# A change to a kernel

A Trainium2 kernel in raw Bass. Each change is traced through the code before it is run; then its result is given, and at the end why.

## The inputs

From the reference program:

~~~python
kernel_name = 'mk_xattn_ffn_d1_seqx_r8_98c636'
~~~

The reference program's inputs, by name, type and shape:

~~~text
x: float32 [4, 256, 128]
ctx_2048: float32 [4, 512, 256]
L0_xattn_Wq: float32 [128, 1024]
L0_xattn_Wkv: float32 [256, 2048]
L0_xattn_null_kv: float32 [2, 64]
L0_xattn_Wout: float32 [1024, 128]
L0_xattn_ln_scale: float32 [128]
L0_xattn_ln_bias: float32 [128]
L0_ffn_ln1_w: float32 [128]
L0_ffn_ln2_w: float32 [128]
L0_ffn_wq: float32 [128, 128]
L0_ffn_wk: float32 [128, 64]
L0_ffn_wv: float32 [128, 64]
L0_ffn_wo: float32 [128, 128]
L0_ffn_router_w: float32 [128, 8]
L0_ffn_w_gate: float32 [8, 128, 448]
L0_ffn_w_up: float32 [8, 128, 448]
L0_ffn_w_down: float32 [8, 448, 128]
~~~

## The kernel

This version passes the check below. Parts that the changes do not touch are left out, as marked.

~~~python
from contextlib import ExitStack
import concourse.bass as bass
from concourse import mybir
F32 = mybir.dt.float32
F32R = mybir.dt.float32r
BF16 = mybir.dt.bfloat16
U32 = mybir.dt.uint32
ALU = mybir.AluOpType
ACT = mybir.ActivationFunctionType
AX_X = mybir.AxisListType.X
P = 128
BANK = 512
B, N, D = 4, 256, 128
TOK = B * N
TT = TOK // P
QT = N // P
# ... lines 17 to 21 left out
X_SCALE = DH ** -0.5
PROJ = 5
FH, KV, HD = 16, 8, 8
REP = FH // KV
F_SCALE = float(HD) ** -0.5
E, HID = 8, 448
# ... lines 28 to 33 stand in the diff
def in_tiles(dram):
# ... lines 35 to 58 stand in the diff
            return ctx.enter_context(nc.sbuf_tensor(name, shape, dt))
        def sem(name):
            return ctx.enter_context(nc.semaphore(name))
# ... lines 62 to 68 left out
        w0 = sb("w0", [P, H])
        xn = sb("xn", [P, TT, D])
# ... lines 71 to 84 stand in the diff
        block = ctx.enter_context(nc.Block())
        @block.sync
        def _(sp):
            sp.dma_start(k.x[:, :, :], in_tiles(dram["x"])).then_inc(x_in, 16)
            sp.dma_start(k.ident[:, :], dram["identity"]).then_inc(const_in, 16)
            for c in range(CT):
                sp.dma_start(wkv_raw[:, c, :], dram["L0_xattn_Wkv"][c * P:(c + 1) * P, :]).then_inc(wkv_in, 16)
            for half in range(2):
                sp.dma_start(wout_raw[half * DH:(half + 1) * DH, :, :],
                             dram["L0_xattn_Wout"].rearrange("(h r) d -> r h d", h=H)).then_inc(wout_in, 16)
        @block.scalar
        def _(act):
            act.dma_start(nk_row[:, :], dram["L0_xattn_null_kv"][0, :].partition_broadcast(P)).then_inc(null_in, 16)
            act.dma_start(nv_col[:, :], dram["L0_xattn_null_kv"][1, :].rearrange("(d o) -> d o", o=1)).then_inc(null_in, 16)
# ... lines 99 to 107 stand in the diff
            for i in range(2):
                last = act.activation(xnT[:, i * BANK:(i + 1) * BANK], pT[i][:, :], ACT.Copy)
            last.then_inc(xnT_ready, 1)
            act.wait_ge(xnT_ready, 1)
            act.activation(k.xnT_hi[:, :], xnT[:, :], ACT.Copy).then_inc(xnT_hi, 1)
            act.wait_ge(wkv_in, 32)
            act.activation(k.wkv_hi[:, :, :], wkv_raw[:, :, :], ACT.Copy).then_inc(wkv_hi_s, 1)
            act.wait_ge(wout_in, 32)
            act.activation(k.wout_hi[:, :, :], wout_raw[:, :, :], ACT.Copy).then_inc(wout_hi_s, 1)
            act.wait_ge(u_ps, 1)
# ... lines 118 to 127 stand in the diff
            pool.tensor_tensor(k.wout_lo[:, :, :], wout_raw[:, :, :], f(k.wout_hi[:, :, :]), ALU.subtract)
# ... lines 129 to 136 stand in the diff
            dve.tensor_copy(diagonal, nv_col[:, :].broadcast_to([DH, H])).then_inc(diag_set, 1)
            dve.wait_ge(wq_in, 32)
            dve.tensor_tensor(nk_wq[:, :, :], wq_raw[:, :, 0, :], nk_row[:, :].unsqueeze(1).broadcast_to([P, H, DH]),
                              ALU.mult).then_inc(w0_mul, 1)
            dve.wait_ge(w0_mul, 1)
            dve.tensor_reduce(w0[:, :], nk_wq[:, :, :], AX_X, ALU.add).then_inc(w0_ready, 1)
            dve.wait_ge(xnT_hi, 1)
            dve.tensor_tensor(k.xnT_lo[:, :], xnT[:, :], f(k.xnT_hi[:, :]), ALU.subtract)
            dve.wait_ge(s0_ps, 1)
            dve.tensor_scalar(k.s0n[:, :, :], pS0[:, :, :], -X_SCALE, None, ALU.mult)
            dve.wait_ge(wkv_hi_s, 1)
            dve.tensor_tensor(k.wkv_lo[:, :, :], wkv_raw[:, :, :], f(k.wkv_hi[:, :, :]), ALU.subtract)
            dve.wait_ge(u_hi_s, 1)
            dve.tensor_tensor(k.u_lo[:, :], pU[:, :], f(k.u_hi[:, :]), ALU.subtract)
        @block.tensor
        def _(pe):
            pe.wait_ge(xn_ready, 1)
            pe.wait_ge(const_in, 16)
            for t in range(TT):
                last = pe.transpose(pT[t // 4][:, (t % 4) * P:(t % 4 + 1) * P], xn[:, t, :], k.ident[:, :])
                if t % 4 == 3:
                    last.then_inc(xnT_ps, 1)
            pe.wait_ge(w0_ready, 1)
            pe.wait_ge(xnT_ready, 1)
            for t in range(TT):
                last = pe.matmul(pS0[:, t, :], xnT[:, t * P:(t + 1) * P], w0[:, :], start=True, stop=True)
            last.then_inc(s0_ps, 1)
            pe.wait_ge(diag_set, 1)
            pe.wait_ge(wout_in, 32)
            for h in range(H):
                last = pe.matmul(pU[:, :], nv_diag[:, h, :], wout_raw[0:DH, h, :], start=h == 0, stop=h == H - 1)
            last.then_inc(u_ps, 1)
def cross_attention(nc, k, dram):
    with ExitStack() as ctx:
        def sb(name, shape, dt=F32):
            return ctx.enter_context(nc.sbuf_tensor(name, shape, dt))
        def sem(name):
            return ctx.enter_context(nc.semaphore(name))
        def bank(name):
            return ctx.enter_context(nc.psum_tensor(name, [P, BANK], F32))
# ... lines 177 to 181 left out
        neg_max, bias, d0, e0, row_sum, total, rinv = (
# ... lines 183 to 187 left out
        pT_hi, pT_lo = (sb(f"pT_{s}", [P, 2, KT, N], F32R) for s in ("hi", "lo"))
        o_hi, o_lo = (sb(f"o_{s}", [P, 2, N], F32R) for s in ("hi", "lo"))
# ... lines 190 to 196 stand in the diff
        p_exp, e0_s, total_s, rinv_s, p0_s, p0_batch_s, p_norm_s = (
            sem(n) for n in ("p_exp", "e0_s", "total_s", "rinv_s", "p0_s", "p0_batch_s", "p_norm_s"))
        t_ps, t_hi_s, t_lo_s = sem("t_ps"), sem("t_hi_s"), sem("t_lo_s")
        o_ps, o_hi_s, o_lo_s, wout_ps = sem("o_ps"), sem("o_hi_s"), sem("o_lo_s"), sem("wout_ps")
        p0_ps, p0_hi_s, p0_lo_s, y_ps, y_out = (sem(n) for n in ("p0_ps", "p0_hi_s", "p0_lo_s", "y_ps", "y_out"))
# ... lines 202 to 205 left out
        AT = {2: [10], 3: [11], 4: [12], 5: [13], 6: [14], 7: [15], 8: [16, 17], 9: [NU, NU + 1], 10: [NU + 2],
              11: [NU + 3], 12: [NU + 4], 13: [NU + 5], 14: [NU + 6], 15: [NU + 7], 16: [None, NU + 8], 17: [NU + 9]}
        FIRST_AT = {-4: [3, 4], -3: [5, 6], -2: [7, 8], -1: [9]}
        BEFORE = [0, 1, 2]
        def units(h, place, last_batch):
            at = (FIRST_AT if h < 2 else AT).get(h, [])[place:place + 1]
# ... lines 212 to 214 left out
        block = ctx.enter_context(nc.Block())
        @block.sync
# ... lines 217 to 225 stand in the diff
                out = unit_bank(u)
                if u >= 10:
# ... lines 228 to 411 left out
        def _(dve):
# ... lines 413 to 433 left out
            def null_score(b, h, t, n=1):
                tiles = k.s0n[:, bass.ds((b + h // H) * QT + t, n), h % H:h % H + 1]
                return tiles.rearrange("p t h -> p (t h)")
            def maxima(b, h):
                at = b * H * QT + QT * h + 1
# ... lines 439 to 499 left out
        def _(pool):
            def normalise_probs(b, h):
                pool.wait_ge(p_exp, b * H * QT + QT * (h + 1))
                pool.wait_ge(e0_s, b * H + h + 1)
                pool.tensor_tensor(total[:, h % H, :], row_sum[:, h % H, :], e0[:, h % H, :], ALU.add).then_inc(total_s, 1)
                if h >= 2:
                    pool.wait_ge(t_ps, b * 2 * H + 2 * (h - 1))
                pool.wait_ge(rinv_s, b * H + h + 1)
                pool.tensor_tensor(p0[:, bass.ds((b + h // H) * QT, QT), h % H:h % H + 1].rearrange("p t h -> p (t h)"),
                                   e0[:, h % H, :], rinv[:, h % H, :], ALU.mult).then_inc(p0_s, 1)
# ... lines 510 to 515 stand in the diff
                for h in BODY:
                    normalise_probs(b, h)
            for h in range(2, H):
                normalise_probs(B - 1, h)
def stage_helpers(nc, ctx):
    def sb(name, shape, dt=F32):
        return ctx.enter_context(nc.sbuf_tensor(name, shape, dt))
    def sem(name):
        return ctx.enter_context(nc.semaphore(name))
    def bank(name, shape=(P, BANK)):
        return ctx.enter_context(nc.psum_tensor(name, list(shape), F32))
# ... lines 527 to 657 stand in the diff
        STACK = 4 * HD
        GROUPS = FH * STACK // P
        VW = 2 * HD + 1
        q_quad = sb("q_quad", [P, 2, QT, FH, 4, HD], F32R)
        k_quad = sb("k_quad", [P, 2, QT, FH, 4, HD], F32R)
        v_all, v_pair = sb("v_all", [P, TT, KV, VW], F32R), sb("v_pair", [P, QT, KV, VW], F32R)
# ... lines 664 to 678 left out
        quad_hi, quad_lo, qkT_ps, qT_all_s, kT_all_s, v_hi_s, v_lo_s, group_s, v_s = (
# ... lines 680 to 684 left out
        block = ctx.enter_context(nc.Block())
# ... lines 686 to 691 left out
        def key_heads(b):
            return k.rk[:, b * QT:(b + 1) * QT, :, :].rearrange("p t g d -> p (t g) d").unsqueeze(2)\
                .broadcast_to([P, QT * KV, REP, HD])
        @block.sync
        def _(sp):
            sp.dma_start(mask_f[:, :], dram["causal"]).then_inc(mask_in, 16)
# ... lines 698 to 704 stand in the diff
                last.then_inc(group_s, 1)
            def values(b, half):
                heads = slice(half * KV // 2, (half + 1) * KV // 2)
                pool.tensor_tensor(v_pair[:, :, heads, :], f(v_all[:, bass.ds(b * QT, QT), heads, :]),
                                   ones.unsqueeze(2).unsqueeze(3).broadcast_to([P, QT, KV // 2, VW]), ALU.mult).then_inc(v_s, 1)
# ... lines 710 to 727 left out
        def _(pe):
            def features_first(b, u):
                src = q_quad if u < 2 else k_quad
# ... lines 731 to 783 left out
            def tokens_first(b, last_batch):
                pe.wait_ge(o_s, (b + 1) * KV)
                pe.wait_ge(t_lo_s, (b + 1) * 2 * KV + (0 if last_batch else 1))
                for t in range(QT):
                    for p in range(KV):
                        for j in range(REP):
                            at = (REP * p + j) * VW
# ... lines 791 to 820 left out
        def _(act):
# ... lines 822 to 835 left out
            def exponentials(b, p):
# ... lines 837 to 839 left out
                for j in range(REP):
                    for t in range(QT):
                        n = (t + 1) * P
                        last = act.activation(p_raw[:, p % 4, j, t, 0:n], s_bank[(p % 2) * REP + j][:, t * N:t * N + n], ACT.Exp,
                                              bias=neg_max[:, t, REP * (p % KV) + j:REP * (p % KV) + j + 1])
# ... lines 845 to 857 left out
            def steps(b, which, last_batch=False):
                end = KV if last_batch else which.stop + 2
                for p in which:
# ... lines 861 to 864 left out
                    if p == KV + 1 < end:
                        probs_head(b, p)
# ... lines 867 to 874 stand in the diff
                    quad_heads(b + 1)
                queries_first(b)
            act.wait_ge(mask_in, 16)
            act.activation(mask[:, :], mask_f[:, :], ACT.Copy).then_inc(consts_s, 1)
# ... lines 879 to 884 left out
        def _(dve):
# ... lines 886 to 932 left out
            def steps(b, which, last_batch=False):
                end = KV if last_batch else which.stop + 2
                for p in which:
# ... lines 936 to 941 left out
                    if 0 <= p - 1 < end and p % 2 == 0:
# ... lines 943 to 949 stand in the diff
                keys_first(b)
# ... lines 951 to 953 left out
            steps(B - 1, BODY, True)
# ... lines 955 to 964 stand in the diff
        topn = sb("topn", [P, TT, 2])
        pT = [bank(f"p_aoT{i}") for i in range(2)]
# ... lines 967 to 1018 stand in the diff
            def link(ins):
# ... lines 1020 to 1045 stand in the diff
            link(dve.tensor_tensor(probs[:, :, :], expd[:, :, :], wide(lrec[:, :]), ALU.mult))
            for t in range(TT):
# ... lines 1048 to 1051 left out
            link(last)
            dve.tensor_copy(top_at_f[:, :, :], top_at[:, :, 0:2])
# ... lines 1054 to 1060 stand in the diff
            link(dve.tensor_tensor(k.weights[:, :, :], pick[:, :, :], pick2[:, :, :], ALU.add))
def fetch_pair(sp, k, dram, g):
    for which, name in enumerate(("L0_ffn_w_gate", "L0_ffn_w_up")):
        sp.dma_start(k.gu_raw[:, which, :, :], dram[name][bass.ds(2 * g, 2), :, :].rearrange("e d m -> d e m"))\
            .then_inc(k.raw_in, 16)
    rows = dram["L0_ffn_w_down"].rearrange("(g e) m d -> g (e m) d", e=2)
    sp.dma_start(k.dn_raw[:, :, :], rows[bass.ds(g, 1), :, :].rearrange("g (s r) d -> r (g s) d", r=P)).then_inc(k.raw_in, 16)
def split_pair(pool, k, g, slot, free=None):
# ... lines 1069 to 1075 stand in the diff
    pool.wait_ge(k.hi_made, g + 1)
    pool.tensor_tensor(k.gu_lo[:, slot, :, :], k.gu_raw[:, :, :, :].rearrange("p a e m -> p a (e m)"),
                       f(k.gu_hi[:, slot, :, :]), ALU.subtract)
    pool.tensor_tensor(k.dn_lo[:, slot, :, :], k.dn_raw[:, :, :], f(k.dn_hi[:, slot, :, :]), ALU.subtract)\
        .then_inc(k.split_s, 1)
def experts(nc, k, dram, out):
    with ExitStack() as ctx:
        sb, sem, bank = stage_helpers(nc, ctx)
# ... lines 1084 to 1100 left out
        block = ctx.enter_context(nc.Block())
# ... lines 1102 to 1104 left out
        def _(sp):
            with sp.Fori(1, PAIRS) as g:
                sp.wait_ge(k.split_s, g)
                fetch_pair(sp, k, dram, g)
            for c in range(CH):
                sp.wait_ge(res_s[c], 1)
                sp.dma_start(in_tiles(out)[:, 4 * c:4 * c + 4, :], res[:, 4 * c:4 * c + 4, :]).then_inc(out_s, 16)
            sp.wait_ge(out_s, CH * 16)
        @block.gpsimd
        def _(pool):
            split_pair(pool, k, 1, 1)
            with pool.Fori(1, PAIRS // 2) as g:
                for slot in range(2):
                    split_pair(pool, k, g * 2 + slot, slot, (down_ps, (g * 2 + slot - 1) * U))
        @block.tensor
        def _(pe):
# ... lines 1121 to 1140 left out
            with pe.Fori(0, PAIRS // 2) as g:
                def gate_up(n):
                    slot, c, s = where(n)
# ... lines 1144 to 1173 left out
        def _(act):
# ... lines 1175 to 1199 left out
        def _(dve):
# ... lines 1201 to 1207 left out
            with dve.Fori(0, PAIRS // 2) as g:
                def weigh(n):
                    slot, c, s = where(n)
# ... lines 1211 to 1240 left out
def build(nc, dram, out):
    k = Kernel()
# ... lines 1243 to 1250 stand in the diff
            k.wq_hi, k.wq_lo = (sw(f"wq_{s}", [P, H, 2, DH]) for s in ("hi", "lo"))
            k.wkv_hi, k.wkv_lo = (sw(f"wkv_{s}", [P, CT, 2 * INNER]) for s in ("hi", "lo"))
            k.wout_hi, k.wout_lo = (sw(f"wout_{s}", [P, H, D]) for s in ("hi", "lo"))
            k.xnT_hi, k.xnT_lo = (sw(f"xnT_{s}", [P, TOK]) for s in ("hi", "lo"))
            k.u_hi, k.u_lo = (sw(f"u_{s}", [H, D]) for s in ("hi", "lo"))
# ... lines 1256 to 1272 stand in the diff
    import numpy as np
    angle = np.arange(N, dtype=np.float32)[:, None] * (1.0 / 10000.0 ** (np.arange(0, HD, 2, dtype=np.float32) / HD)).astype(np.float32)
    cos, sin = np.cos(angle), np.sin(angle)
# ... lines 1276 to 1283 left out
def kernel(**inputs):
# ... lines 1285 to 1289 left out
    dram = {name: nc.dram_tensor(f"in_{name}", a.shape, mybir.dt.from_np(a.dtype), kind="ExternalInput").ap()
# ... lines 1291 to 1295 left out
~~~

## The check

Each version is built for the chip and then run in the instruction-level simulator with its race detector on. The run must end, and the outputs must be finite and agree with the reference within bounds. A version can fail by a data race, a semaphore race, a deadlock, NaN or inf, wrong values, a read of memory that it has not written, or a refusal by the build. The simulator fills memory that was never written with NaN and refuses most reads of bytes that still belong to an earlier tile.

## Change 1, to the kernel above

~~~diff
--- before.py
+++ after.py
@@ -28,6 +28,7 @@
 PAIRS = E // 2
 SLABS = 2 * HID // P
 CH = TOK // BANK
+LN_EPS, RMS_EPS = 1e-5, 1e-6
 MASKED = -1e30
 def f(ap):
     return ap.bitcast(F32)
@@ -35,24 +36,14 @@
     return dram.rearrange("b (t p) d -> p (b t) d", p=P)
 class Kernel:
     pass
-def layer_stats(dve, sems, src, stats, mean_var, tiles=TT):
-    for t in range(tiles):
-        last = dve.bn_stats(stats[:, t, :], src[:, t, :])
-    last.then_inc(sems["stats"], 1)
-    dve.wait_ge(sems["stats"], 1)
-    for t in range(tiles):
+def token_stats(dve, tiles, src, stats, mean_var, done, aggregated):
+    for t in tiles:
+        last = dve.bn_stats(stats[:, t, :], src(t))
+    last.then_inc(done, 1)
+    dve.wait_ge(done, aggregated - 1)
+    for t in tiles:
         last = dve.bn_aggr(mean_var[:, t, :], stats[:, t, :])
-    last.then_inc(sems["var"], 1)
-def normalise(dve, sems, src, mean_var, std, rstd, dst, tiles=TT):
-    dve.wait_ge(sems["std"], 1)
-    dve.reciprocal(rstd[:, 0:tiles], std[:, 0:tiles]).then_inc(sems["rstd"], 1)
-    dve.wait_ge(sems["rstd"], 1)
-    for t in range(tiles):
-        last = dve.tensor_scalar(dst[:, t, :], src[:, t, :], mean_var[:, t, 0:1], rstd[:, t:t + 1],
-                                 ALU.subtract, ALU.mult)
-    return last
-def norm_sems(sem, name):
-    return {k: sem(f"{name}_{k}") for k in ("stats", "var", "std", "rstd")}
+    last.then_inc(done, 1)
 def load_and_split(nc, k, dram):
     with ExitStack() as ctx:
         def sb(name, shape, dt=F32):
@@ -71,14 +62,14 @@
         xnT = sb("xnT", [P, TOK])
         stats = sb("stats1", [P, TT, 6])
         mean_var = sb("mean_var1", [P, TT, 2])
-        std, rstd = sb("std1", [P, TT]), sb("rstd1", [P, TT])
+        shifted, rstd = sb("shifted1", [P, TT]), sb("rstd1", [P, TT])
         pT = [ctx.enter_context(nc.psum_tensor(f"p_xnT{i}", [P, BANK], F32)) for i in range(2)]
         pS0 = ctx.enter_context(nc.psum_tensor("p_s0", [P, TT, H], F32))
         pU = ctx.enter_context(nc.psum_tensor("p_u", [H, D], F32))
         x_in, wq_in, wkv_in = sem("x_in"), sem("wq_in"), sem("wkv_in")
         wout_in, null_in, const_in = sem("wout_in"), sem("null_in"), sem("const_in")
-        eps_set, diag_zero, diag_set = sem("eps_set"), sem("diag_zero"), sem("diag_set")
-        norm = norm_sems(sem, "ln1")
+        diag_zero, diag_set = sem("diag_zero"), sem("diag_set")
+        x_var, x_shifted, x_rstd = sem("x_var"), sem("x_shifted"), sem("x_rstd")
         xn_ready, xnT_ps, xnT_ready, xnT_hi = sem("xn_ready"), sem("xnT_ps"), sem("xnT_ready"), sem("xnT_hi_s")
         w0_mul, w0_ready, s0_ps, u_ps, u_hi_s = sem("w0_mul"), sem("w0_ready"), sem("s0_ps"), sem("u_ps"), sem("u_hi_s")
         wq_hi_s, wkv_hi_s, wout_hi_s = sem("wq_hi_s"), sem("wkv_hi_s"), sem("wout_hi_s")
@@ -99,9 +90,6 @@
             for half in range(2):
                 act.dma_start(wq_raw[:, :, half, :],
                               dram["L0_xattn_Wq"].rearrange("c (h d) -> c h d", h=H)).then_inc(wq_in, 16)
-            act.wait_ge(norm["var"], 1)
-            act.wait_ge(eps_set, 1)
-            act.activation(std[:, :], mean_var[:, :, 1], ACT.Sqrt, bias=k.eps[:, 0:1]).then_inc(norm["std"], 1)
             act.wait_ge(wq_in, 32)
             act.activation(k.wq_hi[:, :, :, :], wq_raw[:, :, :, :], ACT.Copy).then_inc(wq_hi_s, 1)
             act.wait_ge(xnT_ps, 2)
@@ -118,10 +106,13 @@
             act.activation(k.u_hi[:, :], pU[:, :], ACT.Copy).then_inc(u_hi_s, 1)
         @block.gpsimd
         def _(pool):
-            for i, eps in enumerate((1e-5, 1e-6, 1.0)):
-                last = pool.memset(k.eps[:, i:i + 1], eps)
-            last.then_inc(eps_set, 1)
+            pool.memset(k.one[:, :], 1.0)
+            pool.memset(k.inv_root[:, :], -0.5)
             pool.memset(nv_diag[:, :, :], 0.0).then_inc(diag_zero, 1)
+            pool.wait_ge(x_var, 2)
+            pool.tensor_scalar(shifted[:, :], mean_var[:, :, 1], LN_EPS, 1.0, ALU.add, ALU.mult).then_inc(x_shifted, 1)
+            pool.wait_ge(x_shifted, 1)
+            pool.tensor_tensor(rstd[:, :], shifted[:, :], k.inv_root[:, :].broadcast_to([P, TT]), ALU.pow).then_inc(x_rstd, 1)
             pool.wait_ge(wq_hi_s, 1)
             pool.tensor_tensor(k.wq_lo[:, :, :, :], wq_raw[:, :, :, :], f(k.wq_hi[:, :, :, :]), ALU.subtract)
             pool.wait_ge(wout_hi_s, 1)
@@ -129,8 +120,12 @@
         @block.vector
         def _(dve):
             dve.wait_ge(x_in, 16)
-            layer_stats(dve, norm, k.x, stats, mean_var)
-            normalise(dve, norm, k.x, mean_var, std, rstd, xn).then_inc(xn_ready, 1)
+            token_stats(dve, range(TT), lambda t: k.x[:, t, :], stats, mean_var, x_var, 2)
+            dve.wait_ge(x_rstd, 1)
+            for t in range(TT):
+                last = dve.tensor_scalar(xn[:, t, :], k.x[:, t, :], mean_var[:, t, 0:1], rstd[:, t:t + 1],
+                                         ALU.subtract, ALU.mult)
+            last.then_inc(xn_ready, 1)
             dve.wait_ge(null_in, 32)
             dve.wait_ge(diag_zero, 1)
             diagonal = nv_diag[:, :, :].rearrange("p a b -> p (a b)")[:, 0:H * H:H + 1]
@@ -190,7 +185,7 @@
         banks = [bank(f"bank{i}") for i in range(8)]
         s_bank, t_bank, y_bank, proj_bank = banks[0:2], banks[2:4], banks[6], banks[7]
         q_bank, o_bank = banks[4][:, 0:N], banks[5][:, 0:N]
-        ctx_in = sem("ctx_in")
+        ctx_in, bias_in, w_in, tables_in = sem("ctx_in"), sem("bias_in"), sem("w_in"), sem("tables_in")
         proj_ps, proj_hi, proj_lo = sem("proj_ps"), sem("proj_hi"), sem("proj_lo")
         q_ps, q_hi_s, q_lo_s = sem("q_ps"), sem("q_hi_s"), sem("q_lo_s")
         s_ps, max_s, bias_s, d0_s = (sem(n) for n in ("s_ps", "max_s", "bias_s", "d0_s"))
@@ -217,9 +212,23 @@
         def _(sp):
             context = dram["ctx_2048"].rearrange("b (t p) c -> p b t c", p=P)
             sp.dma_start(ctx_raw[:, :, :], context[:, 0, :, :]).then_inc(ctx_in, 16)
+            sp.dma_start(k.bias_row[:, :], dram["L0_xattn_ln_bias"].partition_broadcast(P)).then_inc(bias_in, 16)
+            at = 0
+            for name, heads in (("L0_ffn_wq", FH), ("L0_ffn_wk", KV), ("L0_ffn_wv", KV)):
+                sp.dma_start(k.wqkv[:, at:at + heads, :], dram[name].rearrange("c (h d) -> c h d", d=HD)).then_inc(w_in, 16)
+                at += heads
+            sp.dma_start(k.ln1_col[:, :], dram["L0_ffn_ln1_w"].rearrange("(d o) -> d o", o=1)).then_inc(w_in, 16)
+            sp.dma_start(k.scale_row[:, :], dram["L0_xattn_ln_scale"].partition_broadcast(P)).then_inc(tables_in, 16)
+            for table, name in ((k.cos, "rope_cos"), (k.sin, "rope_sin")):
+                sp.dma_start(table[:, :, :], dram[name].rearrange("(t p) d -> p t d", p=P)).then_inc(tables_in, 16)
+            sp.dma_start(k.wo[:, :], dram["L0_ffn_wo"]).then_inc(tables_in, 16)
+            sp.dma_start(k.router[:, :], dram["L0_ffn_router_w"]).then_inc(tables_in, 16)
+            sp.dma_start(k.ln2_row[:, :], dram["L0_ffn_ln2_w"].partition_broadcast(P)).then_inc(tables_in, 16)
+            sp.dma_start(k.iota[:, :], dram["expert_ids"].partition_broadcast(P)).then_inc(tables_in, 16)
             with sp.Fori(0, B - 1) as b:
                 sp.wait_ge(proj_ps, b * NU + CT)
                 sp.dma_start(ctx_raw[:, :, :], context[:, bass.ds(b + 1, 1), :, :].rearrange("p b t c -> p (b t) c")).then_inc(ctx_in, 16)
+            sp.wait_ge(tables_in, 7 * 16)
         @block.tensor
         def _(pe):
             def unit(b, u):
@@ -510,6 +519,11 @@
                 for t in range(QT):
                     pool.tensor_scalar(p_norm[:, h % 2, t, :], p_raw[:, h % 2, t, :], rinv[:, h % H, t:t + 1], 1.0,
                                        ALU.mult, ALU.mult).then_inc(p_norm_s, 1)
+            pool.wait_ge(bias_in, 16)
+            pool.tensor_tensor(k.x[:, :, :], k.x[:, :, :], over_tiles(k.bias_row), ALU.add)
+            pool.wait_ge(w_in, 4 * 16)
+            pool.tensor_tensor(k.wqkv[:, :, :], k.wqkv[:, :, :], k.ln1_col[:, :].unsqueeze(2).broadcast_to([P, FH + 2 * KV, HD]),
+                               ALU.mult)
             for h in range(2):
                 normalise_probs(0, h)
             with pool.Fori(0, B - 1) as b:
@@ -527,131 +541,122 @@
     return sb, sem, bank
 def over_tiles(row, tiles=TT):
     return row[:, :].unsqueeze(1).broadcast_to([P, tiles, D])
-def over_width(col, tiles=TT):
-    return col[:, 0:tiles].unsqueeze(2).broadcast_to([P, tiles, D])
 def residual_and_projections(nc, k, dram):
     with ExitStack() as ctx:
         sb, sem, bank = stage_helpers(nc, ctx)
-        scale_row, bias_row, ln1_row = sb("scale_row", [P, D]), sb("bias_row", [P, D]), sb("ln1_row", [P, D])
-        wqkv = sb("wqkv", [P, FH + 2 * KV, HD])
-        cos, sin = sb("cos", [P, QT, HD]), sb("sin", [P, QT, HD])
-        x_bias, yn, h, sq = (sb(n, [P, TT, D]) for n in ("x_bias", "yn", "h_rms", "sq"))
+        yn, h = sb("yn", [P, TT, D]), sb("h_rms", [P, TT, D])
         hT = sb("hT", [P, TOK])
-        stats, mean_var = sb("stats3", [P, TT, 6]), sb("mean_var3", [P, TT, 2])
-        std, rstd = sb("std3", [P, TT]), sb("rstd3", [P, TT])
-        sum_sq, rms, rrms = sb("sum_sq", [P, TT]), sb("rms", [P, TT]), sb("rrms", [P, TT])
-        qkv = sb("qkv", [P, TT, FH + 2 * KV, HD])
+        stats_y, stats_x = sb("stats_y", [P, TT, 6]), sb("stats_x", [P, TT, 6])
+        mv_y, mv_x = sb("mv_y", [P, TT, 2]), sb("mv_x", [P, TT, 2])
+        rstd_y, rstd_x, square, var_z, rms_z, to_h = (
+            sb(n, [P, TT]) for n in ("rstd_y", "rstd_x", "square", "var_z", "rms_z", "to_h"))
         turned = sb("turned", [P, TT, FH + KV, HD])
         pY = [bank(f"p_y{i}", (P, 4, D)) for i in range(2)]
         pH = [bank(f"p_h{i}") for i in range(2)]
         pQ = [bank(f"p_qkv{i}", (P, 2, FH + 2 * KV, HD)) for i in range(4)]
-        rows_in, w_in, rope_in = sem("rows_in"), sem("w_in"), sem("rope_in")
-        x_bias_s, y_ps, y_var, y_std, x1_var, x1_std, sq_s, rms_s = (
-            sem(n) for n in ("x_bias_s", "y_ps3", "y_var", "y_std", "x1_var", "x1_std", "sq_s", "rms_s"))
-        h_s, hT_ps, hT_s, qkv_ps, qkv_s, step = (
-            sem(n) for n in ("h_s", "hT_ps", "hT_s", "qkv_ps", "qkv_s", "dve_step3"))
+        y_ps, y_var, y_rstd, yn_s, x1_s, x1_var, to_h_s, pool_step = (
+            sem(n) for n in ("y_ps3", "y_var", "y_rstd", "yn_s", "x1_s", "x1_var", "to_h_s", "pool_step3"))
+        h_s, hT_ps, hT_s, qkv_ps, qkv_s = (sem(n) for n in ("h_s", "hT_ps", "hT_s", "qkv_ps", "qkv_s"))
+        turned_s = [sem(f"turned_{e}") for e in ("dve", "pool")]
+        cos_s = [sem(f"cos_{e}") for e in ("dve", "pool")]
         block = ctx.enter_context(nc.Block())
-        @block.sync
-        def _(sp):
-            sp.dma_start(scale_row[:, :], dram["L0_xattn_ln_scale"].partition_broadcast(P)).then_inc(rows_in, 16)
-            sp.dma_start(bias_row[:, :], dram["L0_xattn_ln_bias"].partition_broadcast(P)).then_inc(rows_in, 16)
-            sp.dma_start(ln1_row[:, :], dram["L0_ffn_ln1_w"].partition_broadcast(P)).then_inc(rows_in, 16)
-            at = 0
-            for name, heads in (("L0_ffn_wq", FH), ("L0_ffn_wk", KV), ("L0_ffn_wv", KV)):
-                sp.dma_start(wqkv[:, at:at + heads, :], dram[name].rearrange("c (h d) -> c h d", d=HD)).then_inc(w_in, 16)
-                at += heads
-            for table, name in ((cos, "rope_cos"), (sin, "rope_sin")):
-                sp.dma_start(table[:, :, :], dram[name].rearrange("(t p) d -> p t d", p=P)).then_inc(rope_in, 16)
+        def half(i):
+            return range(4 * i, 4 * i + 4)
+        def rotate(engine, which, i, heads, dst):
+            n = heads.stop - heads.start
+            engine.wait_ge(qkv_s, 2 * i + 2)
+            for par in range(QT):
+                tiles = slice(4 * i + par, 4 * i + 4, QT)
+                src, out = k.qkv[:, tiles, heads, :], turned[:, tiles, heads, :]
+                sin_b = k.sin[:, par, :].unsqueeze(1).unsqueeze(1)
+                for a, b in ((0, HD // 2), (HD // 2, 0)):
+                    last = engine.tensor_tensor(out[:, :, :, a:a + HD // 2], src[:, :, :, b:b + HD // 2],
+                                                sin_b[:, :, :, a:a + HD // 2].broadcast_to([P, 2, n, HD // 2]), ALU.mult)
+            last.then_inc(turned_s[which], 1)
+            engine.wait_ge(turned_s[which], i + 1)
+            for par in range(QT):
+                src = k.qkv[:, 4 * i + par:4 * i + 4:QT, heads, :]
+                last = engine.tensor_tensor(src, src, k.cos[:, par, :].unsqueeze(1).unsqueeze(1).broadcast_to([P, 2, n, HD]), ALU.mult)
+            last.then_inc(cos_s[which], 1)
+            engine.wait_ge(cos_s[which], i + 1)
+            tiles = slice(4 * i, 4 * i + 4)
+            engine.tensor_tensor(dst[:, tiles, :, :], k.qkv[:, tiles, heads, :], turned[:, tiles, heads, :], ALU.add)
         @block.gpsimd
         def _(pool):
-            pool.wait_ge(rows_in, 48)
-            pool.tensor_tensor(x_bias[:, :, :], k.x[:, :, :], over_tiles(bias_row), ALU.add).then_inc(x_bias_s, 1)
+            count = [0]
+            def link(ins):
+                count[0] += 1
+                ins.then_inc(pool_step, 1)
+                pool.wait_ge(pool_step, count[0])
+            def inverse_root(dst, src, eps):
+                link(pool.tensor_scalar(dst, src, eps, 1.0, ALU.add, ALU.mult))
+                return pool.tensor_tensor(dst, dst, k.inv_root[:, :].broadcast_to([P, TT // 2]), ALU.pow)
+            for i in range(2):
+                t = slice(4 * i, 4 * i + 4)
+                pool.wait_ge(y_var, 2 * i + 2)
+                inverse_root(rstd_y[:, t], mv_y[:, t, 1], RMS_EPS).then_inc(y_rstd, 1)
+            for i in range(2):
+                t = slice(4 * i, 4 * i + 4)
+                pool.wait_ge(x1_var, 2 * i + 2)
+                link(inverse_root(rstd_x[:, t], mv_x[:, t, 1], LN_EPS))
+                link(pool.tensor_tensor(square[:, t], rstd_x[:, t], rstd_x[:, t], ALU.mult))
+                link(pool.tensor_tensor(var_z[:, t], square[:, t], mv_x[:, t, 1], ALU.mult))
+                link(inverse_root(rms_z[:, t], var_z[:, t], RMS_EPS))
+                pool.tensor_tensor(to_h[:, t], rms_z[:, t], rstd_x[:, t], ALU.mult).then_inc(to_h_s, 1)
+            for t in range(TT):
+                pool.tensor_scalar(k.z[:, t, :], k.x1[:, t, :], mv_x[:, t, 0:1], rstd_x[:, t:t + 1], ALU.subtract, ALU.mult)
+            for i in range(2):
+                rotate(pool, 1, i, slice(FH, FH + KV), k.rk)
         @block.scalar
         def _(act):
-            act.wait_ge(y_var, 1)
-            act.activation(std[:, :], mean_var[:, :, 1], ACT.Sqrt, bias=k.eps[:, 1:2]).then_inc(y_std, 1)
-            act.wait_ge(x1_var, 1)
-            act.activation(std[:, :], mean_var[:, :, 1], ACT.Sqrt, bias=k.eps[:, 0:1]).then_inc(x1_std, 1)
-            act.wait_ge(sq_s, 1)
-            act.activation(rms[:, :], sum_sq[:, :], ACT.Sqrt, bias=k.eps[:, 1:2], scale=1.0 / D).then_inc(rms_s, 1)
             for i in range(2):
                 act.wait_ge(hT_ps, i + 1)
                 act.activation(hT[:, i * BANK:(i + 1) * BANK], pH[i][:, :], ACT.Copy).then_inc(hT_s, 1)
             for i in range(4):
                 act.wait_ge(qkv_ps, i + 1)
-                act.activation(qkv[:, 2 * i:2 * i + 2, :, :], pQ[i][:, :, :, :], ACT.Copy).then_inc(qkv_s, 1)
+                act.activation(k.qkv[:, 2 * i:2 * i + 2, :, :], pQ[i][:, :, :, :], ACT.Copy).then_inc(qkv_s, 1)
         @block.tensor
         def _(pe):
             for t in range(TT):
                 last = pe.transpose(pY[t // 4][:, t % 4, :], k.yT[:, t * P:(t + 1) * P], k.ident[:, :])
-            last.then_inc(y_ps, 1)
-            pe.wait_ge(h_s, 1)
-            for t in range(TT):
-                last = pe.transpose(pH[t // 4][:, (t % 4) * P:(t % 4 + 1) * P], h[:, t, :], k.ident[:, :])
                 if t % 4 == 3:
-                    last.then_inc(hT_ps, 1)
-            pe.wait_ge(w_in, 48)
+                    last.then_inc(y_ps, 1)
+            for i in range(2):
+                pe.wait_ge(h_s, i + 1)
+                for t in half(i):
+                    last = pe.transpose(pH[i][:, (t % 4) * P:(t % 4 + 1) * P], h[:, t, :], k.ident[:, :])
+                last.then_inc(hT_ps, 1)
             for t in range(TT):
                 if t % 4 == 0:
                     pe.wait_ge(hT_s, t // 4 + 1)
-                last = pe.matmul(pQ[t // 2][:, t % 2, :, :], hT[:, t * P:(t + 1) * P], wqkv[:, :, :], start=True, stop=True)
+                last = pe.matmul(pQ[t // 2][:, t % 2, :, :], hT[:, t * P:(t + 1) * P], k.wqkv[:, :, :], start=True, stop=True)
                 if t % 2:
                     last.then_inc(qkv_ps, 1)
         @block.vector
         def _(dve):
-            count = [0]
-            def link(ins):
-                count[0] += 1
-                ins.then_inc(step, 1)
-                dve.wait_ge(step, count[0])
-            def stats_of(tile):
-                for t in range(TT):
-                    last = dve.bn_stats(stats[:, t, :], tile(t))
-                link(last)
-                for t in range(TT):
-                    last = dve.bn_aggr(mean_var[:, t, :], stats[:, t, :])
-                return last
-            def normalised(dst, tile):
-                link(dve.reciprocal(rstd[:, :], std[:, :]))
-                for t in range(TT):
-                    last = dve.tensor_scalar(dst[:, t, :], tile(t), mean_var[:, t, 0:1], rstd[:, t:t + 1],
-                                             ALU.subtract, ALU.mult)
-                link(last)
-            dve.wait_ge(y_ps, 1)
-            stats_of(lambda t: pY[t // 4][:, t % 4, :]).then_inc(y_var, 1)
-            dve.wait_ge(y_std, 1)
-            normalised(yn, lambda t: pY[t // 4][:, t % 4, :])
-            dve.wait_ge(rows_in, 48)
-            link(dve.tensor_tensor(yn[:, :, :], yn[:, :, :], over_tiles(scale_row), ALU.mult))
-            dve.wait_ge(x_bias_s, 1)
-            link(dve.tensor_tensor(k.x1[:, :, :], yn[:, :, :], x_bias[:, :, :], ALU.add))
-            stats_of(lambda t: k.x1[:, t, :]).then_inc(x1_var, 1)
-            dve.wait_ge(x1_std, 1)
-            normalised(k.z, lambda t: k.x1[:, t, :])
-            link(dve.tensor_tensor(sq[:, :, :], k.z[:, :, :], k.z[:, :, :], ALU.mult))
-            dve.tensor_reduce(sum_sq[:, :], sq[:, :, :], AX_X, ALU.add).then_inc(sq_s, 1)
-            dve.wait_ge(rms_s, 1)
-            link(dve.reciprocal(rrms[:, :], rms[:, :]))
-            link(dve.tensor_tensor(sq[:, :, :], k.z[:, :, :], over_width(rrms), ALU.mult))
-            dve.tensor_tensor(h[:, :, :], sq[:, :, :], over_tiles(ln1_row), ALU.mult).then_inc(h_s, 1)
-            dve.wait_ge(qkv_s, 4)
-            dve.wait_ge(rope_in, 32)
-            NQK = FH + KV
-            for par in range(QT):
-                src, dst = qkv[:, par::QT, 0:NQK, :], turned[:, par::QT, :, :]
-                sin_b = sin[:, par, :].unsqueeze(1).unsqueeze(1)
-                for a, b in ((0, HD // 2), (HD // 2, 0)):
-                    last = dve.tensor_tensor(dst[:, :, :, a:a + HD // 2], src[:, :, :, b:b + HD // 2],
-                                             sin_b[:, :, :, a:a + HD // 2].broadcast_to([P, TT // QT, NQK, HD // 2]), ALU.mult)
-            link(last)
-            dve.tensor_copy(k.v[:, :, :, :], qkv[:, :, NQK:, :])
-            for par in range(QT):
-                cos_b = cos[:, par, :].unsqueeze(1).unsqueeze(1).broadcast_to([P, TT // QT, NQK, HD])
-                src = qkv[:, par::QT, 0:NQK, :]
-                last = dve.tensor_tensor(src, src, cos_b, ALU.mult)
-            link(last)
-            dve.tensor_tensor(k.rq[:, :, :, :], qkv[:, :, 0:FH, :], turned[:, :, 0:FH, :], ALU.add)
-            link(dve.tensor_tensor(k.rk[:, :, :, :], qkv[:, :, FH:NQK, :], turned[:, :, FH:NQK, :], ALU.add))
+            for i in range(2):
+                dve.wait_ge(y_ps, i + 1)
+                token_stats(dve, half(i), lambda t: pY[i][:, t % 4, :], stats_y, mv_y, y_var, 2 * i + 2)
+            for i in range(2):
+                for t in half(i):
+                    last = dve.scalar_tensor_tensor(yn[:, t, :], pY[i][:, t % 4, :], mv_y[:, t, 0:1], k.scale_row[:, :],
+                                                    ALU.subtract, ALU.mult)
+                last.then_inc(yn_s, 1)
+                dve.wait_ge(yn_s, i + 1)
+                dve.wait_ge(y_rstd, i + 1)
+                for t in half(i):
+                    last = dve.scalar_tensor_tensor(k.x1[:, t, :], yn[:, t, :], rstd_y[:, t:t + 1], k.x[:, t, :],
+                                                    ALU.mult, ALU.add)
+                last.then_inc(x1_s, 1)
+                dve.wait_ge(x1_s, i + 1)
+                token_stats(dve, half(i), lambda t: k.x1[:, t, :], stats_x, mv_x, x1_var, 2 * i + 2)
+            for i in range(2):
+                dve.wait_ge(to_h_s, i + 1)
+                for t in half(i):
+                    last = dve.tensor_scalar(h[:, t, :], k.x1[:, t, :], mv_x[:, t, 0:1], to_h[:, t:t + 1], ALU.subtract, ALU.mult)
+                last.then_inc(h_s, 1)
+            for i in range(2):
+                rotate(dve, 0, i, slice(0, FH), k.rq)
 def self_attention(nc, k, dram):
     with ExitStack() as ctx:
         sb, sem, bank = stage_helpers(nc, ctx)
@@ -698,7 +703,7 @@
             fetch_pair(sp, k, dram, 0)
         @block.gpsimd
         def _(pool):
-            ones = k.eps[:, 2:3]
+            ones = k.one[:, :]
             def group(b, g):
                 for dst, src in ((qT, qT_all), (kT, kT_all)):
                     last = pool.tensor_tensor(dst[:, g, :], f(src[:, g, bass.ds(b * N, N)]), ones.broadcast_to([P, N]), ALU.mult)
@@ -867,8 +872,8 @@
                     if 0 <= p - 1 < end and p % 2:
                         output_copy(b, p - 1)
             quad_heads(0)
-            act.activation(v_all[:, :, :, 0:HD], k.v[:, :, :, :], ACT.Copy)
-            act.activation(v_all[:, :, :, 2 * HD], k.eps[:, 2:3].unsqueeze(2).broadcast_to([P, TT, KV]), ACT.Copy)\
+            act.activation(v_all[:, :, :, 0:HD], k.qkv[:, :, FH + KV:, :], ACT.Copy)
+            act.activation(v_all[:, :, :, 2 * HD], k.one[:, :].unsqueeze(2).broadcast_to([P, TT, KV]), ACT.Copy)\
                 .then_inc(v_hi_s, 1)
             for b in range(B):
                 if b + 1 < B:
@@ -943,7 +948,7 @@
                         output_copy(b, p - 1)
             quad_tails(0)
             dve.wait_ge(v_hi_s, 1)
-            dve.tensor_tensor(v_all[:, :, :, HD:2 * HD], k.v[:, :, :, :], f(v_all[:, :, :, 0:HD]), ALU.subtract).then_inc(v_lo_s, 1)
+            dve.tensor_tensor(v_all[:, :, :, HD:2 * HD], k.qkv[:, :, FH + KV:, :], f(v_all[:, :, :, 0:HD]), ALU.subtract).then_inc(v_lo_s, 1)
             for b in range(B):
                 if b + 1 < B:
                     quad_tails(b + 1)
@@ -955,10 +960,9 @@
 def route(nc, k, dram):
     with ExitStack() as ctx:
         sb, sem, bank = stage_helpers(nc, ctx)
-        wo, router, ln2_row, iota = sb("wo", [P, D]), sb("router", [P, E]), sb("ln2_row", [P, D]), sb("iota", [P, E])
         aoT, h2T = sb("aoT", [P, TOK]), sb("h2T", [P, TOK])
         sq, h2 = sb("sq5", [P, TT, D]), sb("h2", [P, TT, D])
-        sum_sq, rms, rrms = sb("sum_sq5", [P, TT]), sb("rms5", [P, TT]), sb("rrms5", [P, TT])
+        sum_sq, mean_sq, rrms = sb("sum_sq5", [P, TT]), sb("mean_sq5", [P, TT]), sb("rrms5", [P, TT])
         logits, expd, probs, pick, pick2 = (sb(n, [P, TT, E]) for n in ("logits", "expd", "probs", "pick", "pick2"))
         top, top_at, top_at_f = sb("top", [P, TT, 8]), sb("top_at", [P, TT, 8], U32), sb("top_at_f", [P, TT, 2])
         lmax, lsum, lrec, tsum, trec = (sb(n, [P, TT]) for n in ("lmax", "lsum", "lrec", "tsum", "trec"))
@@ -967,52 +971,61 @@
         pA = [bank(f"p_att{i}", (P, 4, D)) for i in range(2)]
         pH = [bank(f"p_h2T{i}") for i in range(2)]
         pL = bank("p_logits", (P, TT, E))
-        w_in, aoT_ps, aoT_s, att_ps, x2_s, sq_s, rms_s, h2_s, h2T_ps, h2T_s, h2T_hi_s, logit_ps, shifted_s, exp_s, step = (
-            sem(f"{n}5") for n in ("w_in", "aoT_ps", "aoT_s", "att_ps", "x2_s", "sq_s", "rms_s", "h2_s", "h2T_ps", "h2T_s",
+        aoT_ps, aoT_s, att_ps, x2_s, sq_s, mean_s, rrms_s, h2_s, h2T_ps, h2T_s, h2T_hi_s, logit_ps, shifted_s, exp_s, step = (
+            sem(f"{n}5") for n in ("aoT_ps", "aoT_s", "att_ps", "x2_s", "sq_s", "mean_s", "rrms_s", "h2_s", "h2T_ps", "h2T_s",
                                    "h2T_hi_s", "logit_ps", "shifted_s", "exp_s", "step"))
         block = ctx.enter_context(nc.Block())
-        @block.sync
-        def _(sp):
-            sp.dma_start(wo[:, :], dram["L0_ffn_wo"]).then_inc(w_in, 16)
-            sp.dma_start(router[:, :], dram["L0_ffn_router_w"]).then_inc(w_in, 16)
-            sp.dma_start(ln2_row[:, :], dram["L0_ffn_ln2_w"].partition_broadcast(P)).then_inc(w_in, 16)
-            sp.dma_start(iota[:, :], dram["expert_ids"].partition_broadcast(P)).then_inc(w_in, 16)
+        def half(i):
+            return range(4 * i, 4 * i + 4)
         @block.tensor
         def _(pe):
-            for t in range(TT):
-                last = pe.transpose(pT[t // 4][:, (t % 4) * P:(t % 4 + 1) * P],
-                                    k.ao[:, t, :, :].rearrange("p h d -> p (h d)"), k.ident[:, :])
-            last.then_inc(aoT_ps, 1)
-            pe.wait_ge(w_in, 64)
-            pe.wait_ge(aoT_s, 1)
-            for t in range(TT):
-                last = pe.matmul(pA[t // 4][:, t % 4, :], aoT[:, t * P:(t + 1) * P], wo[:, :], start=True, stop=True)
-            last.then_inc(att_ps, 1)
-            pe.wait_ge(h2_s, 1)
-            for t in range(TT):
-                last = pe.transpose(pH[t // 4][:, (t % 4) * P:(t % 4 + 1) * P], h2[:, t, :], k.ident[:, :])
-            last.then_inc(h2T_ps, 1)
-            pe.wait_ge(h2T_s, 1)
-            for t in range(TT):
-                last = pe.matmul(pL[:, t, :], h2T[:, t * P:(t + 1) * P], router[:, :], start=True, stop=True)
+            for i in range(2):
+                for t in half(i):
+                    last = pe.transpose(pT[i][:, (t % 4) * P:(t % 4 + 1) * P],
+                                        k.ao[:, t, :, :].rearrange("p h d -> p (h d)"), k.ident[:, :])
+                last.then_inc(aoT_ps, 1)
+            for i in range(2):
+                pe.wait_ge(aoT_s, i + 1)
+                for t in half(i):
+                    last = pe.matmul(pA[i][:, t % 4, :], aoT[:, t * P:(t + 1) * P], k.wo[:, :], start=True, stop=True)
+                last.then_inc(att_ps, 1)
+            for i in range(2):
+                pe.wait_ge(h2_s, i + 1)
+                for t in half(i):
+                    last = pe.transpose(pH[i][:, (t % 4) * P:(t % 4 + 1) * P], h2[:, t, :], k.ident[:, :])
+                last.then_inc(h2T_ps, 1)
+            for i in range(2):
+                pe.wait_ge(h2T_s, i + 1)
+                for t in half(i):
+                    last = pe.matmul(pL[:, t, :], h2T[:, t * P:(t + 1) * P], k.router[:, :], start=True, stop=True)
             last.then_inc(logit_ps, 1)
         @block.scalar
         def _(act):
-            act.wait_ge(aoT_ps, 1)
-            for i in range(2):
-                last = act.activation(aoT[:, i * BANK:(i + 1) * BANK], pT[i][:, :], ACT.Copy)
-            last.then_inc(aoT_s, 1)
-            act.wait_ge(sq_s, 1)
-            act.activation(rms[:, :], sum_sq[:, :], ACT.Sqrt, bias=k.eps[:, 1:2], scale=1.0 / D).then_inc(rms_s, 1)
-            act.wait_ge(h2T_ps, 1)
-            for i in range(2):
-                last = act.activation(h2T[:, i * BANK:(i + 1) * BANK], pH[i][:, :], ACT.Copy)
-            last.then_inc(h2T_s, 1)
-            for i in range(2):
-                last = act.activation(k.h2T_hi[:, i * BANK:(i + 1) * BANK], pH[i][:, :], ACT.Copy)
-            last.then_inc(h2T_hi_s, 1)
+            for i in range(2):
+                act.wait_ge(aoT_ps, i + 1)
+                act.activation(aoT[:, i * BANK:(i + 1) * BANK], pT[i][:, :], ACT.Copy).then_inc(aoT_s, 1)
+            for i in range(2):
+                act.wait_ge(x2_s, i + 1)
+                for t in half(i):
+                    last = act.activation(sq[:, t, :], k.x2[:, t, :], ACT.Square, accum_out=sum_sq[:, t:t + 1])
+                last.then_inc(sq_s, 1)
+            for i in range(2):
+                act.wait_ge(h2T_ps, i + 1)
+                act.activation(h2T[:, i * BANK:(i + 1) * BANK], pH[i][:, :], ACT.Copy).then_inc(h2T_s, 1)
+            act.wait_ge(h2T_s, 2)
+            for i in range(2):
+                last = act.activation(k.h2T_hi[:, i * BANK:(i + 1) * BANK], h2T[:, i * BANK:(i + 1) * BANK], ACT.Copy)
+                last.then_inc(h2T_hi_s, 1)
             act.wait_ge(shifted_s, 1)
             act.activation(expd[:, :, :], logits[:, :, :], ACT.Exp).then_inc(exp_s, 1)
+        @block.gpsimd
+        def _(pool):
+            for i in range(2):
+                t = slice(4 * i, 4 * i + 4)
+                pool.wait_ge(sq_s, i + 1)
+                pool.tensor_scalar(mean_sq[:, t], sum_sq[:, t], 1.0 / D, RMS_EPS, ALU.mult, ALU.add).then_inc(mean_s, 1)
+                pool.wait_ge(mean_s, i + 1)
+                pool.tensor_tensor(rrms[:, t], mean_sq[:, t], k.inv_root[:, :].broadcast_to([P, TT // 2]), ALU.pow).then_inc(rrms_s, 1)
         @block.vector
         def _(dve):
             count = [0]
@@ -1020,26 +1033,24 @@
                 count[0] += 1
                 ins.then_inc(step, 1)
                 dve.wait_ge(step, count[0])
-            dve.wait_ge(att_ps, 1)
-            for i in range(2):
-                last = dve.tensor_tensor(k.x2[:, 4 * i:4 * i + 4, :], k.z[:, 4 * i:4 * i + 4, :], pA[i][:, :, :], ALU.add)
-            last.then_inc(x2_s, 1)
-            dve.wait_ge(x2_s, 1)
-            link(dve.tensor_tensor(sq[:, :, :], k.x2[:, :, :], k.x2[:, :, :], ALU.mult))
-            dve.tensor_reduce(sum_sq[:, :], sq[:, :, :], AX_X, ALU.add).then_inc(sq_s, 1)
-            dve.wait_ge(rms_s, 1)
-            link(dve.reciprocal(rrms[:, :], rms[:, :]))
-            link(dve.tensor_tensor(sq[:, :, :], k.x2[:, :, :], over_width(rrms), ALU.mult))
-            dve.wait_ge(w_in, 64)
-            dve.tensor_tensor(h2[:, :, :], sq[:, :, :], over_tiles(ln2_row), ALU.mult).then_inc(h2_s, 1)
-            dve.wait_ge(h2T_hi_s, 1)
-            for i in range(2):
-                dve.tensor_tensor(k.h2T_lo[:, i * BANK:(i + 1) * BANK], pH[i][:, :], f(k.h2T_hi[:, i * BANK:(i + 1) * BANK]), ALU.subtract)
+            for i in range(2):
+                dve.wait_ge(att_ps, i + 1)
+                dve.tensor_tensor(k.x2[:, 4 * i:4 * i + 4, :], k.z[:, 4 * i:4 * i + 4, :], pA[i][:, :, :], ALU.add).then_inc(x2_s, 1)
+            for i in range(2):
+                dve.wait_ge(x2_s, i + 1)
+                dve.wait_ge(rrms_s, i + 1)
+                for t in half(i):
+                    last = dve.scalar_tensor_tensor(h2[:, t, :], k.x2[:, t, :], rrms[:, t:t + 1], k.ln2_row[:, :], ALU.mult, ALU.mult)
+                last.then_inc(h2_s, 1)
             def wide(col, n=E):
                 return col.unsqueeze(2).broadcast_to([P, TT, n])
             dve.wait_ge(logit_ps, 1)
             link(dve.tensor_reduce(lmax[:, :], pL[:, :, :], AX_X, ALU.max))
             dve.tensor_tensor(logits[:, :, :], pL[:, :, :], wide(lmax[:, :]), ALU.subtract).then_inc(shifted_s, 1)
+            for i in range(2):
+                cols = slice(i * BANK, (i + 1) * BANK)
+                dve.wait_ge(h2T_hi_s, i + 1)
+                dve.tensor_tensor(k.h2T_lo[:, cols], h2T[:, cols], f(k.h2T_hi[:, cols]), ALU.subtract)
             dve.wait_ge(exp_s, 1)
             link(dve.tensor_reduce(lsum[:, :], expd[:, :, :], AX_X, ALU.add))
             link(dve.reciprocal(lrec[:, :], lsum[:, :]))
@@ -1054,7 +1065,7 @@
             link(dve.tensor_tensor(tsum[:, :], top[:, :, 0], top[:, :, 1], ALU.add))
             link(dve.reciprocal(trec[:, :], tsum[:, :]))
             link(dve.tensor_tensor(topn[:, :, :], top[:, :, 0:2], wide(trec[:, :], 2), ALU.mult))
-            ids = iota[:, :].unsqueeze(1).broadcast_to([P, TT, E])
+            ids = k.iota[:, :].unsqueeze(1).broadcast_to([P, TT, E])
             for i, one in enumerate((pick, pick2)):
                 link(dve.tensor_tensor(one[:, :, :], ids, wide(top_at_f[:, :, i]), ALU.is_equal))
                 link(dve.tensor_tensor(one[:, :, :], one[:, :, :], wide(topn[:, :, i]), ALU.mult))
@@ -1069,7 +1080,7 @@
     pool.wait_ge(k.raw_in, (g + 1) * 48)
     if free is not None:
         pool.wait_ge(*free)
-    pool.tensor_tensor(k.dn_hi[:, slot, :, :], k.dn_raw[:, :, :], k.eps[:, 2:3].unsqueeze(2).broadcast_to([P, SLABS, D]),
+    pool.tensor_tensor(k.dn_hi[:, slot, :, :], k.dn_raw[:, :, :], k.one[:, :].unsqueeze(2).broadcast_to([P, SLABS, D]),
                        ALU.mult)
     pool.tensor_scalar(k.gu_hi[:, slot, :, :], k.gu_raw[:, :, :, :].rearrange("p a e m -> p a (e m)"), 1.0, 1.0,
                        ALU.mult, ALU.mult).then_inc(k.hi_made, 1)
@@ -1243,8 +1254,13 @@
     with ExitStack() as ctx:
         def sb(name, shape, dt=F32):
             return ctx.enter_context(nc.sbuf_tensor(name, shape, dt))
-        k.x, k.ident, k.eps = sb("x", [P, TT, D]), sb("ident", [P, P]), sb("eps", [P, 3])
+        k.x, k.ident = sb("x", [P, TT, D]), sb("ident", [P, P])
+        k.one, k.inv_root = sb("one", [P, 1]), sb("inv_root", [P, 1])
         k.yT = sb("yT", [P, TOK])
+        k.bias_row, k.scale_row, k.ln2_row = (sb(n, [P, D]) for n in ("bias_row", "scale_row", "ln2_row"))
+        k.wqkv, k.ln1_col = sb("wqkv", [P, FH + 2 * KV, HD]), sb("ln1_col", [P, 1])
+        k.cos, k.sin = sb("cos", [P, QT, HD]), sb("sin", [P, QT, HD])
+        k.wo, k.router, k.iota = sb("wo", [P, D]), sb("router", [P, E]), sb("iota", [P, E])
         with ExitStack() as own:
             def sw(name, shape, dt=F32R):
                 return own.enter_context(nc.sbuf_tensor(name, shape, dt))
@@ -1256,17 +1272,18 @@
             k.s0n = sw("s0n", [P, TT, H], F32)
             load_and_split(nc, k, dram)
             cross_attention(nc, k, dram)
-        k.x1, k.x2, k.z = (sb(n, [P, TT, D]) for n in ("x1", "x2", "z"))
-        k.rq, k.rk, k.v = sb("rq", [P, TT, FH, HD]), sb("rk", [P, TT, KV, HD]), sb("v", [P, TT, KV, HD])
+        k.x1, k.z = (sb(n, [P, TT, D]) for n in ("x1", "z"))
+        k.rq, k.rk = sb("rq", [P, TT, FH, HD]), sb("rk", [P, TT, KV, HD])
+        k.qkv = sb("qkv", [P, TT, FH + 2 * KV, HD])
         k.ao = sb("ao", [P, TT, FH, HD])
-        k.h2T_hi, k.h2T_lo = sb("h2T_hi", [P, TOK], F32R), sb("h2T_lo", [P, TOK], F32R)
-        k.weights = sb("weights", [P, TT, E])
         k.gu_raw, k.dn_raw = sb("gu_raw", [P, 2, 2, HID]), sb("dn_raw", [P, SLABS, D])
         k.gu_hi, k.gu_lo = (sb(f"gu_{s}", [P, 2, 2, 2 * HID], F32R) for s in ("hi", "lo"))
         k.dn_hi, k.dn_lo = (sb(f"dn_{s}", [P, 2, SLABS, D], F32R) for s in ("hi", "lo"))
         k.raw_in, k.hi_made, k.split_s = (ctx.enter_context(nc.semaphore(n)) for n in ("raw_in", "hi_made", "split_s"))
         residual_and_projections(nc, k, dram)
         self_attention(nc, k, dram)
+        k.x2, k.weights = sb("x2", [P, TT, D]), sb("weights", [P, TT, E])
+        k.h2T_hi, k.h2T_lo = sb("h2T_hi", [P, TOK], F32R), sb("h2T_lo", [P, TOK], F32R)
         route(nc, k, dram)
         experts(nc, k, dram, out)
 def shape_constants():
~~~

### Trace

1. The diff in order.
- `token_stats` replaces `layer_stats`, `normalise` and `norm_sems`; `LN_EPS` and `RMS_EPS` appear.
- `load_and_split`: `shifted` replaces `std`, semaphores `x_var`, `x_shifted`, `x_rstd`, and an inverse root on gpsimd.
- `cross_attention`: 12 new sync DMAs on `bias_in`, `w_in`, `tables_in`; gpsimd updates `k.x` and `k.wqkv` in place.
- `residual_and_projections`: work by halves, `pY`, `pH`, `pQ` kept, rotation split over two engines, values left in `k.qkv`.
- `self_attention`: `k.one` for `k.eps[:, 2:3]`, `k.qkv[:, :, FH + KV:, :]` for `k.v`.
- `route`: halves, Square with `accum_out`, new gpsimd block, `h2T_lo` from SBUF.
- `split_pair` and `build`: `k.one`, new persistent constants, `x2`, `weights`, `h2T_*` allocated later.

2. `token_stats` in the first stage. Could its self-wait pass early? `x_var` goes to 1 on the eighth `bn_stats`, the wait is for `aggregated - 1` = 1, and the eighth `bn_aggr` makes it 2. Only Vector increments it. gpsimd waits for 2, so `mean_var` is complete. Vector issues the `xn` operations after `x_rstd` reaches 1, which follows `x_var` 2, so its own scalars have landed too.

3. gpsimd memsets `k.inv_root` without an increment, then reads it in `pow`. Is it written? The `shifted` operation comes later on that engine, and `wait_ge(x_shifted, 1)` stands before the `pow`. Each core handles its own 16 partitions of both instructions, so nothing crosses cores. The Trainium skill ("GPSIMD Engine Reference") warns only about partitions that a different core wrote. The operands are SBUF fp32, [P, 8] against a [P, 1] broadcast; the value is `(var + 1e-5) ** -0.5`. The skill does not say that `pow` is illegal there.

4. DMA counts in `cross_attention`. `bias_in`: one, wait 16. `w_in`: three weights plus `ln1_col`, wait 64. `tables_in`: `scale_row`, cos, sin, `wo`, `router`, `ln2_row`, `iota` are seven, wait 112. Every wait asks for the full total of its semaphore, so partial engine increments cannot fool it. Weight destinations are heads 0:16, 16:24, 24:32, which fills all 32 heads of `k.wqkv`.

5. Does the in-place `k.x` addition meet a reader? `xn` and the statistics read `k.x` in the previous Block; the printed parts of this one do not. The Vector reads of `k.x` come in the next Block. Folding `ln1` into `k.wqkv` multiplies partition c by `ln1[c]`, the contraction axis of `hT`. This equals the old scaling of `h`. Both updates stand before the probability loops and wait only on DMAs that sync issues unconditionally, so they add no cycle.

6. Residual, y half. PE increments `y_ps` at t=3 and t=7; Vector reads `pY[0]` while PE writes `pY[1]`, which are different banks. `y_var` runs 1, 2, 3, 4; self-waits are 1 and 3; gpsimd waits are 2 and 4. Does `yn` for i=1 read `mv_y[:, 4:8, 0]` before the second `bn_aggr` finished? `wait_ge(yn_s, 1)` is on a later instruction of the strict FIFO queue, and this was passed before i=1. For i=0 the needed aggregates precede the wait for 3. Closed for both.

7. `x1` waits for `yn_s` i+1 and `y_rstd` i+1. gpsimd needs `y_var` 4 for its second root, and Vector posts 4 before its first `y_rstd` wait, so no cycle. Arithmetic: `(y - mean) * scale * rstd + (x + bias)` agrees with the old order apart from rounding. `x1_var` runs 1 to 4 and is waited at 1, 3 by Vector and 2, 4 by gpsimd.

8. gpsimd chain. Each `link` raises `pool_step` and waits on the total. For each half: add eps, `pow` linked, square linked, `var_z` linked, add eps, `pow` linked, then `to_h`. Every dependent pair has a wait. Since z has zero mean, its mean square is `var * rstd²`, so `(var_z + 1e-6) ** -0.5 * rstd_x` equals the old RMS factor times the old `rstd`. `k.z` reads `x1` after `x1_var` 4, and both of its pointer scalars are fp32.

9. `h`, transposes and projections. `h_s` i+1 gates `pH[i]`; ACT copies `pH[0]` while PE may write `pH[1]`. `pQ[t // 2]` holds 2×256 fp32, one bank of 2048 bytes; ACT copies after `qkv_ps`. Bank total 2+2+4 = 8.

10. Rotation. Half 0 waits for `qkv_s` 2, tiles 0 to 3; half 1 for 4, tiles 4 to 7. Parity slices are 0,2 and 1,3, then 4,6 and 5,7, matching position tile t % 2. `turned_s` is waited before cos overwrites `k.qkv`; `cos_s` is waited before the addition. Could the two engines meet? Vector owns heads 0:16, gpsimd 16:24, in both `k.qkv` and `turned`; ACT's later copies land in tiles 4 to 7. The strided patterns interleave, but no bytes coincide. Heads 24:32 stay unrotated, which is what `v_all` later reads.

11. `self_attention` replacements: `k.one[:, :]` is [P, 1], the same shape as `k.eps[:, 2:3]`, and holds 1.0. `k.qkv` heads 24:32 give [P, 8, 8, 8] as `k.v` did.

12. `route`. `aoT_ps`, `aoT_s`, `att_ps`, `x2_s` each count to 2 with matching waits, and neighbouring halves use different banks. ACT squares after `x2_s`; `sq_s` gives gpsimd `sum/128 + 1e-6`, then `mean_s`, `pow`, `rrms_s`. Vector waits for its own `x2_s` and for `rrms_s`. ACT reaches Square after both `aoT` copies, which depend only on PE, so there is no cycle.

13. Router tail. `pL` is read only after `logit_ps`, following all eight matmuls. ACT waits for `h2T_s` 2 before `h2T_hi`, and Vector waits for `h2T_hi_s` i+1 before `h2T_lo`, covering `h2T` as well. ACT makes `h2T_hi` before waiting on `shifted_s`; Vector posts `shifted_s` before it waits on `h2T_hi_s`. Free of cycles.

14. Lifetimes and space. `x2`, `weights`, `h2T_hi`, `h2T_lo` are first written in `route`, after their new allocation. The expert prefetch writes `gu_raw` and `dn_raw`, which still precede it. Cross-attention grows by about 3.8 KB per partition; its total cannot be formed because its allocations are left out. Self-attention shrinks: 14.6 KB of `x2`, `v`, `h2T_*`, `weights` leave, and about 12 KB arrives.

15. No fault follows from the printed lines. The riskiest new access is the shared in-place rotation of `k.qkv`, closed by the disjoint head slices together with `engine.wait_ge(turned_s[which], i + 1)` and the `qkv_s` waits. Remaining doubts are `pow` on gpsimd and the unseen cross-attention space. The forecast is a pass.

Verdict before the run: it passes the check (chance of passing: 80 in 100).

### Result

The version passed the check.

## Why change 1 passed

A near version failed with a data race:

~~~text
RaceCondition: Single-core race (core 0)
READ(h2T) without proper synchronization with prior op WRITE(h2T) which is Activation instruction #824, but this READ is only synchronized with Activation instructions through #823.
Prior Instruction I-6218 : ACT Activation wait:S[h2T_ps5]>=1 out=[dt.float32@h2T_set:[[1024, 128], [1, 512]]] in=[dt.float32@p_h2T0_set:[[512, 128], [1, 512]], 0, 1, 0] func=ActivationFunctionType.Copy  update:S[h2T_s5]++1
Current Instruction I-6221 : ACT Activation out=[dt.float32r@h2T_hi_set:[[1024, 128], [1, 512]]] in=[dt.float32@h2T_set:[[1024, 128], [1, 512]], 0, 1, 0] func=ActivationFunctionType.Copy  update:S[h2T_hi_s5]++1
~~~

From that version to this one:

~~~diff
--- before.py
+++ after.py
@@ -1013,4 +1013,5 @@
                 act.wait_ge(h2T_ps, i + 1)
                 act.activation(h2T[:, i * BANK:(i + 1) * BANK], pH[i][:, :], ACT.Copy).then_inc(h2T_s, 1)
+            act.wait_ge(h2T_s, 2)
             for i in range(2):
                 last = act.activation(k.h2T_hi[:, i * BANK:(i + 1) * BANK], h2T[:, i * BANK:(i + 1) * BANK], ACT.Copy)
~~~

The easiest place to break is the ScalarE part of `route`. Before the change `k.h2T_hi` was copied from `pH[i]`. It is now copied from `h2T`, which the same engine has just written, so two activations on one queue form a read-after-write through SBUF.

The line that keeps it right is `act.wait_ge(h2T_s, 2)`. Only the two `h2T` copies increment `h2T_s`, once each, so the value 2 means that both halves have landed before either `h2T_hi` copy starts.

The near version differs by that line alone. Its message names I-6218, the Copy from `p_h2T0` into `h2T` that updates `h2T_s5`, and I-6221, the Copy from `h2T` into `h2T_hi` that carries no wait. The read was ordered only through Activation instruction #823, while the writer is #824. The increment existed, but ScalarE did not wait for it.

The rule that decides the case is in the message: queue order does not cover the writer's completion. The VectorE page of the Trainium skill agrees and reports one ScalarE case on trn2, an accumulator output read stale as the next operation's `scale`. For this exact pair of copies the effect on a chip was not run.

VectorE's `h2T_lo` reads `h2T` behind `h2T_hi_s`, which is posted after the ScalarE wait, so it is covered too.

The trace in hindsight. The forecast was right. Step 13 decided it: it names the wait for `h2T_s` 2 before `h2T_hi` and the cover for `h2T_lo`. Step 15 ranked the rotation of `k.qkv` as the riskiest access instead, though its closing lines do hold.

Step 14 is false in "grows by about 3.8 KB per partition". The new constants are 1536 + 1024 + 4 + 128 + 512 + 32 + 32 bytes, and `one` and `inv_root` use 4 less than `eps`: 3264 bytes. Hence "about 12 KB arrives" is also false: 8192 + 3264 = 11456 bytes. Self-attention still shrinks, by 3136 bytes.

The cross-attention total rested on left-out allocations. The pass settles that space and the build's acceptance of `pow` on gpsimd.

To carry over. When a copy's source moves from PSUM to an SBUF tensor that the same engine has just written, check for a wait on the writer's semaphore before the read, at a count that covers every part read.
